# A change to a kernel

A Trainium2 kernel in raw Bass. Each change is traced through the code before it is run; then its result is given, and at the end why.

## The inputs

From the reference program:

~~~python
kernel_name = 'mk_adj_ffn_d1_adj_r2_6849b8'
~~~

The reference program's inputs, by name, type and shape:

~~~text
x: float32 [8, 1024, 128]
adj: int32 [1024, 1024]
L0_gnn_W: float32 [128, 128]
L0_gnn_a: float32 [256, 1]
L0_ffn_Wq_pk: float32 [128, 1024]
L0_ffn_pk_keys: float32 [2, 128, 8, 64]
L0_ffn_Wq: float32 [128, 1024]
L0_ffn_keys_table: float32 [131072, 128]
L0_ffn_values_table: float32 [131072, 128]
L0_ffn_Wo: float32 [1024, 128]
~~~

## The kernel

This version passes the check below. Parts that the changes do not touch are left out, as marked.

~~~python
from contextlib import ExitStack
import concourse.bass as bass
from concourse import mybir
ALU = mybir.AluOpType
ACT = mybir.ActivationFunctionType
F32 = mybir.dt.float32
BF16 = mybir.dt.bfloat16
I32 = mybir.dt.int32
U32 = mybir.dt.uint32
AX_X = mybir.AxisListType.X
P = 128
BATCH = 8
N = 1024
TILES = N // P
HEADS = 8
DK = 64
TOPK = 16
NUM_KV = P * P
# ... lines 19 to 25 stand in the diff
TAKEN = -3e38
STAIRS = [(0, 1, 16), (1, 1, 8), (2, 2, 5), (4, 4, 3), (8, 8, 1)]
CAND = sum(i * j for _, i, j in STAIRS)
def gat_and_product_key_attention(nc, x, adj, W, WT, a, WqpkT, keysT, Wq, table, Wo, out):
    with ExitStack() as ctx:
        def sb(name, shape, dt=F32):
            return ctx.enter_context(nc.sbuf_tensor(name, shape, dt))
        def bank(name, shape):
            return ctx.enter_context(nc.psum_tensor(name, shape, F32))
        def sem(name):
# ... lines 36 to 43 stand in the diff
        w_t = sb("w_t", [P, P])
        a_sb = sb("a_sb", [P, 2])
        a_ext = sb("a_ext", [P, P + 1])
        w_dst = sb("w_dst", [P, P])
# ... lines 48 to 50 left out
        wq_cur = sb("wq_cur", [P, P])
        xin = sb("xin", [P, TILES, P])
        hn = sb("hn", [P, N])
        hnT = sb("hnT", [P, N])
        wh = sb("wh", [P, TILES, P + 1])
        dst = sb("dst", [P, N])
# ... lines 57 to 69 left out
        xt = sb("xt", [P, 2, P])
# ... lines 71 to 73 left out
        cand = sb("cand", [P, 2, CAND])
        cleft = sb("cleft", [P, CAND])
        top = sb("top", [P, TOPK])
# ... lines 77 to 89 stand in the diff
        qT = sb("qT", [P, TILES * P])
        prob = sb("prob", [P, N])
        probT = sb("probT", [P, N])
        oT = sb("oT", [P, P])
        nmax = sb("nmax", [P, 1])
# ... lines 95 to 110 stand in the diff
        out_dma = sem("out_dma")
        rows_dma = [sem(f"rows_dma{t}") for t in range(UNITS)]
        consts = sem("consts")
# ... lines 114 to 117 left out
        pk_copied = sem("pk_copied")
# ... lines 119 to 124 left out
        hnT_copied = sem("hnT_copied")
        wh_mm = sem("wh_mm")
        wh_copied = sem("wh_copied")
        dst_mm = sem("dst_mm")
        dst_copied = sem("dst_copied")
# ... lines 130 to 132 left out
        g_tp_copied = sem("g_tp_copied")
        g_mm = sem("g_mm")
        g_neg = sem("g_neg")
# ... lines 136 to 138 left out
        g_xn = sem("g_xn")
        g_xnT = sem("g_xnT")
        g_xnT_copied = sem("g_xnT_copied")
        xt_copied = sem("xt_copied")
        sim_mm = sem("sim_mm")
        sim_read = sem("sim_read")
        wq_copied = sem("wq_copied")
        q_mm = sem("q_mm")
        q_copied = sem("q_copied")
        top_ready = sem("top_ready")
        exp_top = sem("exp_top")
        idx_ready = sem("idx_ready")
        rows_summed = sem("rows_summed")
        diag_ready = sem("diag_ready")
        pw_mm = sem("pw_mm")
        k_tp = sem("k_tp")
        k_copied = sem("k_copied")
        s_mm = sem("s_mm")
        max_ready = sem("max_ready")
        p_exp = sem("p_exp")
        p_tp = sem("p_tp")
        p_copied = sem("p_copied")
        o_mm = sem("o_mm")
        o_copied = sem("o_copied")
        y_mm = sem("y_mm")
        y_added = sem("y_added")
# ... lines 165 to 168 left out
        HALVES = [1 + (t >= 4) for t in range(TILES)]
        HALVES_ALL = sum(HALVES)
        def halves(n, t):
            return n * HALVES_ALL + sum(HALVES[:t])
# ... lines 173 to 178 left out
        def _(sp):
# ... lines 180 to 182 left out
            sp.dma_start(a_sb[:], a).then_inc(in_dma, 16)
            sp.dma_start(wpk_t, WqpkT).then_inc(in_dma, 16)
            sp.dma_start(keys_t, keysT).then_inc(in_dma, 16)
            sp.dma_start(wq[:], Wq.rearrange("p (h n) -> p h n", h=HEADS)).then_inc(in_dma, 16)
            sp.dma_start(wo[:], Wo.rearrange("(h p) n -> p h n", p=P)).then_inc(in_dma, 16)
            sp.dma_start(mask[:].bitcast(I32), adj.rearrange("(t p) n -> p t n", p=P)).then_inc(adj_dma, 16)
            def stores(b):
                for t in range(TILES):
                    sp.wait_ge(y_added, b * HEADS * UNITS + (HEADS - 1) * UNITS + t + 1)
                    sp.sem_inc(sp_mark, 1)
# ... lines 193 to 212 stand in the diff
            nc.gpsimd.affine_select(out=ident[:], in_=ident[:], compare_op=ALU.not_equal, fill=1.0,
                                    base=0, pattern=[[-1, P]], channel_multiplier=1).then_inc(consts, 1)
            nc.gpsimd.affine_select(out=causal[:], in_=causal[:], compare_op=ALU.is_ge, fill=-BIG,
                                    base=0, pattern=[[-1, P]], channel_multiplier=1).then_inc(consts, 1)
            def gathers(t):
                for k in range(TOPK):
                    pool.indirect_dma_start(
                        out=ring[:, t % RING, k, :], out_offset=None, in_=table,
                        in_offset=bass.IndirectOffsetOnAxis(ap=idx[:, t, k:k + 1], axis=0),
                        bounds_check=HEADS * NUM_KV - 1, oob_is_err=True).then_inc(rows_dma[t], 16)
# ... lines 223 to 236 left out
        def _(act):
            def projection(bn):
                act.wait_ge(hvar, bn + 1)
                nc.scalar.activation(rstd[:], mv[:, :, 1], ACT.Sqrt).then_inc(hstd, 1)
                for c in range(2):
                    act.wait_ge(hn_tp, 2 * bn + c + 1)
                    nc.scalar.copy(hnT[:, c * 512:(c + 1) * 512], ps_p[:, c, :]).then_inc(hnT_copied, 1)
                for t in range(TILES):
                    act.wait_ge(wh_mm, TILES * bn + t + 1)
# ... lines 246 to 265 stand in the diff
                               ps_t[:, 1, :]).then_inc(g_xnT_copied, 1)
            def choose_begin(b, a_unit, t):
                if not isinstance(a_unit, int) or a_unit >= 2:
                    act.wait_ge(q_mm, a_unit - 1)
                act.wait_ge(g_xnT_copied, b * TILES + t + 1)
                act.sem_inc(act_mark, 1)
                nc.scalar.copy(xt[:, t % 2, :],
                               xnT[:, bass.ds(b % 2, 1), t * P:(t + 1) * P].rearrange("p o n -> p (o n)")) \
# ... lines 274 to 280 stand in the diff
                                     accum_out=ewsum[:, 0:1]).then_inc(exp_top, 1)
            def query_weights(h, heads_done):
                act.wait_ge(q_mm, heads_done * UNITS)
                act.sem_inc(act_mark, 1)
                nc.scalar.copy(wq_cur[:], wq[:, bass.ds(h, 1), :].rearrange("p o n -> p (o n)")) \
# ... lines 286 to 293 stand in the diff
                act.wait_ge(k_tp, n * UNITS + t + 1)
                nc.scalar.copy(kT[:, t * P:(t + 1) * P], ps_t[:, 0, :]).then_inc(k_copied, 1)
            def attend(n, t):
                cols = (t + 1) * P
                act.wait_ge(max_ready, n * UNITS + t + 1)
                nc.scalar.activation(prob[:, 0:cols], ps_s[:, 0:cols], ACT.Exp, bias=nmax[:, 0:1],
                                     accum_out=psum_row[:, 0:1]).then_inc(p_exp, 1)
                for c in range(HALVES[t]):
                    m = min(512, cols - 512 * c)
                    act.wait_ge(p_tp, halves(n, t) + c + 1)
                    nc.scalar.copy(probT[:, c * 512:c * 512 + m], ps_p[:, c, 0:m]).then_inc(p_copied, 1)
                act.wait_ge(o_mm, n * UNITS + t + 1)
                nc.scalar.copy(oT[:], oT_ps).then_inc(o_copied, 1)
            for g in range(4):
                act.wait_ge(pk_mm, g + 1)
                nc.scalar.copy(pk[:].rearrange("p h s n -> p (h s n)")[:, g * 512:(g + 1) * 512],
                               ps_p[:, g % 2, :]).then_inc(pk_copied, 1)
            act.wait_ge(aux_mm, 1)
            nc.scalar.copy(w_ext[:, P:P + 1], wh_ps[:, 0:1]).then_inc(aux_copied, 1)
            nc.scalar.copy(w_dst[:], wh_ps[:, 1:P + 1]).then_inc(aux_copied, 1)
# ... lines 314 to 342 stand in the diff
            last = BATCH - 1
            with act.Fori(0, HEADS - 1) as h:
                head(last, h, last * HEADS + h, False, True)
            head(last, HEADS - 1, BATCH * HEADS - 1, False, False)
# ... lines 347 to 358 stand in the diff
                    ins.then_inc(hn_tp, 1)
                for t in range(TILES):
                    pe.wait_ge(hnT_copied, 2 * bn + t // 4 + 1)
                    if t:
                        pe.wait_ge(wh_copied, TILES * bn + t)
                    else:
                        pe.wait_ge(g_neg, TILES * bn)
                        pe.wait_ge(aux_copied, 2)
# ... lines 367 to 389 stand in the diff
                for j in range(TILES):
# ... lines 391 to 417 stand in the diff
                ins.then_inc(pw_mm, 1)
# ... lines 419 to 431 stand in the diff
                    m = min(512, cols - 512 * c)
                    nc.tensor.matmul(ps_s[:, c * 512:c * 512 + m], q, kT[:, c * 512:c * 512 + m],
                                     start=True, stop=(c < HALVES[t] - 1))
                nc.tensor.matmul(ps_s[:, t * P:cols], ident[:], causal[:], start=False, stop=True) \
                    .then_inc(s_mm, 1)
# ... lines 437 to 461 stand in the diff
            pe.wait_ge(in_dma, 7 * 16)
            for g in range(4):
                if g >= 2:
                    pe.wait_ge(pk_copied, g - 1)
                for j in range(4):
                    m = 4 * g + j
                    ins = nc.tensor.matmul(ps_p[:, g % 2, j * P:(j + 1) * P], wpk_t[:, m, :], keys_t[:, m, :],
                                           start=True, stop=True)
                ins.then_inc(pk_mm, 1)
            pe.wait_ge(a_ready, 2)
# ... lines 472 to 498 stand in the diff
            last = BATCH - 1
            with pe.Fori(0, HEADS - 1) as h:
# ... lines 501 to 503 left out
        def _(dve):
            steps = [0]
            def step(ins):
                steps[0] += 1
                ins.then_inc(dve_step, 1)
                return steps[0]
            def after(count):
                dve.wait_ge(dve_step, count)
# ... lines 512 to 515 left out
            def projection(bn):
                dve.wait_ge(x_dma, 16 * (bn + 1))
                for t in range(TILES):
                    c = step(nc.vector.bn_stats(stat[:, t, :], xin[:, t, :]))
                after(c)
                for t in range(TILES):
                    c = step(nc.vector.bn_aggr(mv[:, t, :], stat[:, t, :]))
                after(c)
                nc.vector.tensor_scalar(mv[:, :, 1], mv[:, :, 1], EPS, None, ALU.add).then_inc(hvar, 1)
                dve.wait_ge(hstd, bn + 1)
                c = step(nc.vector.reciprocal(rstd[:], rstd[:]))
                after(c)
                dve.wait_ge(g_mm, TILES * bn)
# ... lines 529 to 536 stand in the diff
                dve.wait_ge(g_exp, g)
                c = step(nc.vector.tensor_tensor(edge[:], dst[:], m, ALU.add))
# ... lines 539 to 547 left out
                after(c1)
                c1 = step(nc.vector.tensor_scalar(row[:, R_NM:R_NM + 1], row[:, R_M0:R_M0 + 1], -1.0, None, ALU.mult))
# ... lines 550 to 555 stand in the diff
                dve.wait_ge(g_mm, g + 1)
                c = step(nc.vector.tensor_scalar(hp[:], wh_ps[:, 0:P], row[:, R_RECIP:R_RECIP + 1], None, ALU.mult))
                after(c)
                nc.vector.tensor_scalar(hneg[:], hp[:], 0.0, None, ALU.min).then_inc(g_neg, 1)
                xrow = xin[:, bass.ds(it, 1), :].rearrange("p o n -> p (o n)")
# ... lines 561 to 566 stand in the diff
                after(c)
                c = step(nc.vector.bn_stats(gstat[:], x1[:]))
                if not first:
                    dve.wait_ge(out_dma, 16 * TILES * (bn - 1))
                c1 = step(nc.vector.tensor_scalar(
                    acc[:, bass.ds(bn % 2, 1), bass.ds(it * P, P)].rearrange("p o n -> p (o n)"),
                    x1[:], 0.0, None, ALU.add))
                after(c)
# ... lines 575 to 580 stand in the diff
                dve.wait_ge(g_xnT, g)
                nc.vector.tensor_scalar(xn[:], x1[:], gmv[:, 0:1], row[:, R_RSTD:R_RSTD + 1],
                                        ALU.subtract, ALU.mult).then_inc(g_xn, 1)
            row_sum = [0]
            def add_row(n, t, k):
# ... lines 586 to 605 stand in the diff
                for s in range(2):
                    after(m[s])
                    m[s] = step(nc.vector.match_replace(left[:, s, :], side[:, s, 0, 0:8], sim[s], TAKEN))
                for s in range(2):
                    step(nc.vector.max_index(sidx[:, s, 0:8], side[:, s, 0, 0:8], sim[s]))
                for s in range(2):
                    after(m[s])
                    m[s] = step(nc.vector.max(side[:, s, 0, 8:16], left[:, s, :]))
                for s in range(2):
                    after(m[s])
                    m[s] = step(nc.vector.max_index(sidx[:, s, 8:16], side[:, s, 0, 8:16], left[:, s, :]))
                after(m[0])
                hrow = head_row[:, bass.ds(h, 1)]
                c = step(nc.vector.tensor_scalar(side[:, 0, 1, :], sidx[:, 0, :], hrow, None, ALU.add))
                after(m[1])
                nc.vector.tensor_scalar(side[:, 1, 1, :], sidx[:, 1, :], float(P), None, ALU.mult) \
                    .then_inc(sim_read, 1)
                return c
            def choose_sums(n, t, a_unit, c, add):
# ... lines 625 to 637 left out
                c = step(nc.vector.max(top[:, 0:8], cand[:, 0, :]))
                add(n, t, PE_ROWS + 3)
# ... lines 640 to 674 stand in the diff
            dve.wait_ge(in_dma, 7 * 16)
            nc.vector.tensor_copy(a_ext[:, 0:1], a_sb[:, 0:1]).then_inc(a_ready, 1)
            nc.vector.tensor_copy(a_ext[:, 1:P + 1], a_sb[:, 1:2].broadcast_to([P, P])).then_inc(a_ready, 1)
            projection(0)
            dve.wait_ge(adj_dma, 16)
            for t in range(TILES):
# ... lines 681 to 688 stand in the diff
            clear_steps()
            def row_max(n, t):
                dve.wait_ge(s_mm, n * UNITS + t + 1)
                nc.vector.tensor_reduce(nmax[:], ps_s[:, 0:(t + 1) * P], AX_X, ALU.max, negate=True) \
                    .then_inc(max_ready, 1)
            def add_head(b, n, t):
                u = n * UNITS + t
                dve.wait_ge(p_exp, u + 1)
                c = step(nc.vector.reciprocal(rz[:], psum_row[:]))
                after(c)
                dve.wait_ge(y_mm, u + 1)
# ... lines 700 to 729 stand in the diff
                    head(b, h, b * HEADS + h, True, True)
            last = BATCH - 1
# ... lines 732 to 734 left out
def kernel(x, adj, L0_gnn_W, L0_gnn_a, L0_ffn_Wq_pk, L0_ffn_pk_keys, L0_ffn_Wq, L0_ffn_keys_table,
# ... lines 736 to 741 left out
    ins = {
# ... lines 743 to 758 left out
~~~

## The check

Each version is built for the chip and then run in the instruction-level simulator with its race detector on. The run must end, and the outputs must be finite and agree with the reference within bounds. A version can fail by a data race, a semaphore race, a deadlock, NaN or inf, wrong values, a read of memory that it has not written, or a refusal by the build. The simulator fills memory that was never written with NaN and refuses most reads of bytes that still belong to an earlier tile.

## Change 1, to the kernel above

~~~diff
--- before.py
+++ after.py
@@ -19,7 +19,7 @@
 KV = 2 * P
 RING = 4
 UNITS = TILES
-PE_ROWS = 6
+PE_ROWS = 8
 EPS = 1e-5
 ALPHA = 0.2
 BIG = 1e30
@@ -36,8 +36,8 @@
             return ctx.enter_context(nc.semaphore(name))
         ident = sb("ident", [P, P])
         causal = sb("causal", [P, P])
-        rank_u = sb("rank_u", [P, CAND], U32)
-        rank = sb("rank", [P, CAND], BF16)
+        rank_u = sb("rank_u", [P, CAND, TOPK], U32)
+        rank = sb("rank", [P, CAND, TOPK], BF16)
         head_row = sb("head_row", [P, HEADS])
         mask = sb("mask", [P, TILES, N])
         w_ext = sb("w_ext", [P, P + 1])
@@ -77,13 +77,14 @@
         ntop = sb("ntop", [P, 1])
         pos = sb("pos", [P, TOPK], U32)
         posb = sb("posb", [P, TOPK], BF16)
-        is_at = sb("is_at", [P, TOPK, CAND], BF16)
-        hot = sb("hot", [P, TOPK, CAND])
+        is_at = sb("is_at", [P, CAND, TOPK], BF16)
+        hot = sb("hot", [P, CAND, TOPK])
         ew = sb("ew", [P, TOPK])
         ewsum = sb("ewsum", [P, 2])
         wgt = sb("wgt", [P, UNITS, TOPK])
         idx = sb("idx", [P, UNITS, TOPK], U32)
         ring = sb("ring", [P, RING, TOPK, KV])
+        part = sb("part", [P, KV])
         kv = sb("kv", [P, TILES, KV])
         diag = sb("diag", [P, PE_ROWS, P])
         kT = sb("kT", [P, TILES * P])
@@ -95,16 +96,16 @@
         psum_row = sb("psum_row", [P, 1])
         rz = sb("rz", [P, 1])
         R_MAX, R_M0, R_NM, R_SUM, R_RECIP, R_STD, R_RSTD = range(7)
-        ps_sim = bank("ps_sim", [P, 2, KV])
-        ps_t = bank("ps_t", [P, 4, P])
-        ps_q = bank("ps_q", [P, 4, P])
+        ps_sim = bank("ps_sim", [P, KV])
+        ps_t = bank("ps_t", [P, 3, P])
+        ps_w = bank("ps_w", [P, 4 * P])
         ps_s = bank("ps_s", [P, N])
         ps_p = bank("ps_p", [P, 2, 4 * P])
-        ps_o = bank("ps_o", [P, 4 * P])
-        pw_ps = ps_q[:, 1:3, :].rearrange("p a b -> p (a b)")
-        oT_ps = ps_o[:, 0:P]
-        y_ps = ps_o[:, P:2 * P]
-        wh_ps = ps_o[:, 2 * P:3 * P + 1]
+        ps_o = bank("ps_o", [P, 2, P])
+        pw_ps = ps_w[:, 0:KV]
+        wh_ps = ps_w[:, KV:KV + P + 1]
+        oT_ps = ps_o[:, 0, :]
+        y_ps = ps_o[:, 1, :]
         in_dma = sem("in_dma")
         adj_dma = sem("adj_dma")
         x_dma = sem("x_dma")
@@ -193,20 +194,23 @@
                     src = acc[:, bass.ds(b % 2, 1), t * P:(t + 1) * P].rearrange("p o n -> p (o n)")
                     dst_ = out[bass.ds(b, 1), t * P:(t + 1) * P, :].rearrange("o p n -> (o p) n")
                     sp.dma_start(dst_, src).then_inc(out_dma, 16)
-            with sp.Fori(0, BATCH - 1) as b:
-                sp.wait_ge(g_neg, (b + 1) * TILES)
-                sp.wait_ge(g_xn, (b + 1) * TILES)
+            def load(b):
+                sp.wait_ge(g_xn, b * TILES)
                 sp.sem_inc(sp_mark, 1)
-                sp.dma_start(xin[:], x[bass.ds(b + 1, 1)].rearrange("o (t p) d -> (o p) t d", p=P)) \
+                sp.dma_start(xin[:], x[bass.ds(b, 1)].rearrange("o (t p) d -> (o p) t d", p=P)) \
                     .then_inc(x_dma, 16)
-                stores(b)
+            load(1)
+            with sp.Fori(2, BATCH) as b:
+                load(b)
+                stores(b - 2)
+            stores(BATCH - 2)
             stores(BATCH - 1)
             sp.wait_ge(out_dma, BATCH * TILES * 16)
         @block.gpsimd
         def _(pool):
             nc.gpsimd.memset(ident[:], 0.0).then_inc(consts, 1)
             nc.gpsimd.memset(causal[:], 0.0).then_inc(consts, 1)
-            nc.gpsimd.iota(rank_u[:], pattern=[[1, CAND]], base=0, channel_multiplier=0).then_inc(consts, 1)
+            nc.gpsimd.iota(rank_u[:], pattern=[[1, CAND], [0, TOPK]], base=0, channel_multiplier=0).then_inc(consts, 1)
             for h in range(HEADS):
                 nc.gpsimd.memset(head_row[:, h:h + 1], float(h * NUM_KV)).then_inc(consts, 1)
             pool.wait_ge(consts, 3 + HEADS)
@@ -246,20 +250,22 @@
                     nc.scalar.copy(wh[:, t, :], wh_ps).then_inc(wh_copied, 1)
                 for c in range(2):
                     act.wait_ge(dst_mm, 2 * bn + c + 1)
-                    nc.scalar.copy(dst[:, c * 512:(c + 1) * 512], ps_s[:, c * 512:(c + 1) * 512]) \
-                        .then_inc(dst_copied, 1)
-            def graph_row(bn, it):
-                g = bn * TILES + it
+                    nc.scalar.copy(dst[:, c * 512:(c + 1) * 512], ps_p[:, c, :]).then_inc(dst_copied, 1)
+            def graph_exp(g):
                 act.wait_ge(g_edge, g + 1)
                 nc.scalar.activation(hn[:], edge[:], ACT.Exp, bias=row[:, R_NM:R_NM + 1],
                                      accum_out=row[:, R_SUM:R_SUM + 1]).then_inc(g_exp, 1)
+            def graph_copy(g):
                 for c in range(2):
                     act.wait_ge(g_tp, 2 * g + c + 1)
                     nc.scalar.copy(hnT[:, c * 512:(c + 1) * 512], ps_p[:, c, :]).then_inc(g_tp_copied, 1)
+            def graph_elu(g):
                 act.wait_ge(g_neg, g + 1)
                 nc.scalar.activation(hneg[:], hneg[:], ACT.Exp).then_inc(g_elu, 1)
+            def graph_sqrt(g):
                 act.wait_ge(g_var, g + 1)
                 nc.scalar.activation(row[:, R_STD:R_STD + 1], row[:, R_STD:R_STD + 1], ACT.Sqrt).then_inc(g_std, 1)
+            def graph_keep(bn, it, g):
                 act.wait_ge(g_xnT, g + 1)
                 act.sem_inc(act_mark, 1)
                 nc.scalar.copy(xnT[:, bass.ds(bn % 2, 1), bass.ds(it * P, P)].rearrange("p o n -> p (o n)"),
@@ -274,7 +280,7 @@
                     .then_inc(xt_copied, 1)
             def choose_query(a_unit, t):
                 act.wait_ge(q_mm, a_unit + 1)
-                nc.scalar.mul(qT[:, t * P:(t + 1) * P], ps_q[:, 0, :], float(P) ** -0.5).then_inc(q_copied, 1)
+                nc.scalar.mul(qT[:, t * P:(t + 1) * P], ps_t[:, 2, :], float(P) ** -0.5).then_inc(q_copied, 1)
             def choose_softmax(a_unit):
                 act.wait_ge(top_ready, a_unit + 1)
                 nc.scalar.activation(ew[:], top[:], ACT.Exp, bias=ntop[:, 0:1],
@@ -286,8 +292,7 @@
                     .then_inc(wq_copied, 1)
             def diagonals(n, t):
                 act.wait_ge(pw_mm, n * UNITS + t)
-                if t == 0:
-                    act.wait_ge(idx_ready, (n + 1) * UNITS)
+                act.wait_ge(idx_ready, n * UNITS + t + 1)
                 for k in range(PE_ROWS):
                     nc.scalar.mul(diag[:, k, :], ident[:], wgt[:, t, k:k + 1]).then_inc(diag_ready, 1)
             def attend_begin(n, t):
@@ -314,29 +319,61 @@
             act.wait_ge(in_dma, 7 * 16)
             nc.scalar.copy(wq_cur[:], wq[:, 0, :]).then_inc(wq_copied, 1)
             projection(0)
+            graph_exp(0)
+            graph_copy(0)
             for it in range(TILES):
-                graph_row(0, it)
+                graph_elu(it)
+                if it < TILES - 1:
+                    graph_exp(it + 1)
+                graph_sqrt(it)
+                graph_keep(0, it, it)
+                if it < TILES - 1:
+                    graph_copy(it + 1)
                 choose_begin(0, it, it)
+                choose_softmax(it)
                 choose_query(it, it)
-                choose_softmax(it)
-            def head(b, h, n, graph, ahead):
-                if ahead:
+            choose_begin(0, UNITS, 0)
+            diagonals(0, 0)
+            query_weights(1, 1)
+            def head(b, h, n, graph, ahead, first=False):
+                if ahead and not first:
                     query_weights((h + 1) % HEADS, n + 1)
                 for t in range(UNITS):
-                    if t == 4 and graph:
-                        graph_row(b + 1, h)
-                    if ahead:
-                        choose_begin(b + (h + 1) // HEADS, (n + 1) * UNITS + t, t)
-                    diagonals(n, t)
+                    if graph:
+                        g = n + TILES
+                        if t == 1:
+                            graph_exp(g)
+                        if t == 2:
+                            graph_copy(g)
+                        if t == 4:
+                            graph_elu(g)
+                        if t == 5:
+                            graph_sqrt(g)
+                        if t == 6:
+                            graph_keep(b + 1, h, g)
                     if t:
                         attend(n, t - 1)
+                    elif not first:
+                        attend(n - 1, UNITS - 1)
+                    if t < UNITS - 1:
+                        diagonals(n, t + 1)
+                    elif ahead:
+                        diagonals(n + 1, 0)
                     if ahead:
+                        t1 = (t + 1) % UNITS
+                        n1 = n + 1 + (t + 1) // UNITS
+                        choose_begin(n1 // HEADS if graph else BATCH - 1, n1 * UNITS + t1, t1)
                         choose_softmax((n + 1) * UNITS + t)
                     attend_begin(n, t)
                     if ahead:
                         choose_query((n + 1) * UNITS + t, t)
-                attend(n, UNITS - 1)
-            with act.Fori(0, BATCH - 1) as b:
+                if not ahead:
+                    attend(n, UNITS - 1)
+            projection(1)
+            head(0, 0, 0, True, True, True)
+            with act.Fori(1, HEADS) as h:
+                head(0, h, h, True, True)
+            with act.Fori(1, BATCH - 1) as b:
                 projection(b + 1)
                 with act.Fori(0, HEADS) as h:
                     head(b, h, b * HEADS + h, True, True)
@@ -347,12 +384,14 @@
         @block.tensor
         def _(pe):
             def projection(bn):
+                if not isinstance(bn, int):
+                    pe.wait_ge(p_copied, halves((bn - 1) * HEADS, 0) - HALVES[-1])
+                elif bn:
+                    pe.wait_ge(g_tp_copied, 2 * TILES)
+                else:
+                    pe.wait_ge(pk_copied, 4)
                 for c in range(2):
                     pe.wait_ge(hn_ready, TILES * bn + 4 * c + 4)
-                    if not isinstance(bn, int):
-                        pe.wait_ge(p_copied, (bn - 1) * HEADS * HALVES_ALL)
-                    else:
-                        pe.wait_ge(pk_copied, 4)
                     for j in range(4):
                         t = 4 * c + j
                         ins = nc.tensor.transpose(ps_p[:, c, j * P:(j + 1) * P], hn[:, t * P:(t + 1) * P], ident[:])
@@ -367,23 +406,16 @@
                     nc.tensor.matmul(wh_ps, hnT[:, t * P:(t + 1) * P], w_ext[:], start=True, stop=True) \
                         .then_inc(wh_mm, 1)
                 for c in range(2):
-                    if not isinstance(bn, int):
-                        pe.wait_ge(p_exp, (bn - 1) * HEADS * UNITS)
-                    nc.tensor.matmul(ps_s[:, c * 512:(c + 1) * 512], w_dst[:], hnT[:, c * 512:(c + 1) * 512],
+                    nc.tensor.matmul(ps_p[:, c, :], w_dst[:], hnT[:, c * 512:(c + 1) * 512],
                                      start=True, stop=True).then_inc(dst_mm, 1)
-            def graph_row(bn, it, n_before):
-                g = bn * TILES + it
+            def graph_transposes(g):
                 pe.wait_ge(g_exp, g + 1)
-                if n_before is None:
-                    pe.wait_ge(hnT_copied, 2)
-                    pe.wait_ge(g_tp_copied, 2 * g)
-                else:
-                    pe.wait_ge(p_copied, halves(n_before, 3))
                 for c in range(2):
                     for j in range(4):
                         t = 4 * c + j
                         ins = nc.tensor.transpose(ps_p[:, c, j * P:(j + 1) * P], hn[:, t * P:(t + 1) * P], ident[:])
                     ins.then_inc(g_tp, 1)
+            def graph_sum(bn, g):
                 pe.wait_ge(wh_copied, TILES * (bn + 1))
                 pe.wait_ge(g_neg, g)
                 pe.wait_ge(g_tp_copied, 2 * g + 2)
@@ -391,27 +423,32 @@
                     ins = nc.tensor.matmul(wh_ps[:, 0:P], hnT[:, j * P:(j + 1) * P], wh[:, j, 0:P],
                                            start=(j == 0), stop=(j == TILES - 1))
                 ins.then_inc(g_mm, 1)
+            def graph_turn(g, queries):
                 pe.wait_ge(g_xn, g + 1)
                 pe.wait_ge(g_xnT_copied, g)
+                pe.wait_ge(q_copied, queries)
                 nc.tensor.transpose(ps_t[:, 1, :], xn[:], ident[:]).then_inc(g_xnT, 1)
             def similarities(h, a_unit, t):
                 pe.wait_ge(xt_copied, a_unit + 1)
-                if not isinstance(a_unit, int) or a_unit >= 2:
-                    pe.wait_ge(sim_read, a_unit - 1)
-                nc.tensor.matmul(ps_sim[:, t % 2, :], xt[:, t % 2, :],
+                pe.wait_ge(sim_read, a_unit)
+                nc.tensor.matmul(ps_sim[:], xt[:, t % 2, :],
                                  pk[:, bass.ds(h, 1), :, :].rearrange("p o s n -> p (o s n)"),
                                  start=True, stop=True).then_inc(sim_mm, 1)
             def query(a_unit, t):
                 pe.wait_ge(q_copied, a_unit)
-                pe.wait_ge(wq_copied, (a_unit - t) // UNITS + 1 if isinstance(a_unit, int) else heads_made[0])
-                nc.tensor.matmul(ps_q[:, 0, :], wq_cur[:], xt[:, t % 2, :], start=True, stop=True) \
+                pe.wait_ge(wq_copied, heads_made[0])
+                nc.tensor.matmul(ps_t[:, 2, :], wq_cur[:], xt[:, t % 2, :], start=True, stop=True) \
                     .then_inc(q_mm, 1)
             heads_made = [1]
-            def weigh(n, t):
+            def weigh(n, t, graph):
                 u = n * UNITS + t
                 pe.wait_ge(rows_dma[t], (n + 1) * TOPK * 16)
                 pe.wait_ge(diag_ready, (u + 1) * PE_ROWS)
                 pe.wait_ge(rows_summed, u)
+                if t == 0:
+                    pe.wait_ge(wh_copied, TILES * batch_made[0])
+                if t == 4 and graph:
+                    pe.wait_ge(g_neg, n + TILES + 1)
                 for k in range(PE_ROWS):
                     ins = nc.tensor.matmul(pw_ps, diag[:, k, :], ring[:, t % RING, k, :],
                                            start=(k == 0), stop=(k == PE_ROWS - 1))
@@ -419,13 +456,13 @@
             def scores(n, t):
                 u = n * UNITS + t
                 pe.wait_ge(rows_summed, u + 1)
-                pe.wait_ge(k_copied, u)
+                pe.wait_ge(q_copied, min((n + 1) * UNITS + t, BATCH * HEADS * UNITS) if isinstance(n, int)
+                           else (n + 1) * UNITS + t)
+                if t == 6:
+                    pe.wait_ge(g_xnT_copied, graph_rows[0])
                 nc.tensor.transpose(ps_t[:, 0, :], kv[:, t, 0:P], ident[:]).then_inc(k_tp, 1)
                 pe.wait_ge(k_copied, u + 1)
-                pe.wait_ge(q_copied, u + 1)
                 pe.wait_ge(p_exp, u)
-                if t == 0:
-                    pe.wait_ge(dst_copied, batch_made[0] * 2)
                 q = qT[:, t * P:(t + 1) * P]
                 cols = (t + 1) * P
                 for c in range(HALVES[t]):
@@ -437,25 +474,25 @@
             batch_made = [1]
             def attend(h, n, t, graph):
                 u = n * UNITS + t
+                first_unit = isinstance(u, int) and u == 0
                 pe.wait_ge(p_exp, u + 1)
                 pe.wait_ge(p_copied, halves(n, t))
-                if t == 3 and graph:
+                if t == 1 and graph:
                     pe.wait_ge(g_tp_copied, graph_rows[0] * 2)
-                if t == 0:
-                    pe.wait_ge(hnT_copied, batch_made[0] * 2)
+                if t == UNITS - 1 or first_unit:
+                    pe.wait_ge(dst_copied, batch_made[0] * 2)
                 for c in range(HALVES[t]):
                     for j in range(4 * c, min(4 * c + 4, t + 1)):
                         ins = nc.tensor.transpose(ps_p[:, c, (j % 4) * P:(j % 4 + 1) * P],
                                                   prob[:, j * P:(j + 1) * P], ident[:])
                     ins.then_inc(p_tp, 1)
-                pe.wait_ge(o_copied, u)
+                pe.wait_ge(y_added, u)
                 pe.wait_ge(p_copied, halves(n, t) + HALVES[t])
                 for j in range(t + 1):
                     ins = nc.tensor.matmul(oT_ps, kv[:, j, P:KV], probT[:, j * P:(j + 1) * P],
                                            start=(j == 0), stop=(j == t))
                 ins.then_inc(o_mm, 1)
                 pe.wait_ge(o_copied, u + 1)
-                pe.wait_ge(y_added, u)
                 nc.tensor.matmul(y_ps, oT[:], wo[:, bass.ds(h, 1), :].rearrange("p o n -> p (o n)"),
                                  start=True, stop=True).then_inc(y_mm, 1)
             graph_rows = [None]
@@ -472,27 +509,51 @@
             nc.tensor.matmul(wh_ps, w_t[:], a_ext[:], start=True, stop=True).then_inc(aux_mm, 1)
             pe.wait_ge(consts, 5 + HEADS)
             projection(0)
+            pe.wait_ge(dst_copied, 2)
+            graph_transposes(0)
+            graph_sum(0, 0)
             for it in range(TILES):
-                graph_row(0, it, None)
+                if it < TILES - 1:
+                    pe.wait_ge(g_tp_copied, 2 * it + 2)
+                    graph_transposes(it + 1)
+                graph_turn(it, it)
                 similarities(0, it, it)
                 query(it, it)
-            def head(b, h, n, graph, ahead):
+                if it < TILES - 1:
+                    graph_sum(0, it + 1)
+            similarities(1, UNITS, 0)
+            def head(b, h, n, graph, ahead, first=False):
                 heads_made[0] = n + 2
                 batch_made[0] = b + 2 if graph else BATCH
+                graph_rows[0] = n + TILES + 1 if graph else BATCH * TILES
                 for t in range(UNITS):
-                    if t == 4 and graph:
-                        graph_row(b + 1, h, n)
-                        graph_rows[0] = n + TILES + 1
-                    if ahead:
-                        similarities((h + 1) % HEADS, (n + 1) * UNITS + t, t)
-                    weigh(n, t)
+                    if graph and t == 3:
+                        pe.wait_ge(rows_summed, n * UNITS + t)
+                        graph_sum(b + 1, n + TILES)
+                    weigh(n, t, graph)
+                    if graph:
+                        if t == 2:
+                            pe.wait_ge(p_copied, halves(n, 1))
+                            graph_transposes(n + TILES)
+                        if t == 6:
+                            graph_turn(n + TILES, (n + 1) * UNITS + t)
                     if t:
                         attend(h, n, t - 1, graph)
+                    elif not first:
+                        attend((h + HEADS - 1) % HEADS, n - 1, UNITS - 1, graph)
                     scores(n, t)
                     if ahead:
                         query((n + 1) * UNITS + t, t)
-                attend(h, n, UNITS - 1, graph)
-            with pe.Fori(0, BATCH - 1) as b:
+                        t1 = (t + 1) % UNITS
+                        n1 = n + 1 + (t + 1) // UNITS
+                        similarities(n1 % HEADS, n1 * UNITS + t1, t1)
+                if not ahead:
+                    attend(h, n, UNITS - 1, graph)
+            projection(1)
+            head(0, 0, 0, True, True, True)
+            with pe.Fori(1, HEADS) as h:
+                head(0, h, h, True, True)
+            with pe.Fori(1, BATCH - 1) as b:
                 projection(b + 1)
                 with pe.Fori(0, HEADS) as h:
                     head(b, h, b * HEADS + h, True, True)
@@ -529,8 +590,7 @@
                 for t in range(TILES):
                     nc.vector.tensor_scalar(hn[:, t * P:(t + 1) * P], xin[:, t, :], mv[:, t, 0:1],
                                             rstd[:, t:t + 1], ALU.subtract, ALU.mult).then_inc(hn_ready, 1)
-            def graph_row(bn, it, first):
-                g = bn * TILES + it
+            def graph_edges(bn, it, g):
                 src = wh[:, bass.ds(it, 1), P:P + 1].rearrange("p o n -> p (o n)")
                 m = mask[:, bass.ds(it, 1), :].rearrange("p o n -> p (o n)")
                 dve.wait_ge(dst_copied, 2 * bn + 2)
@@ -550,6 +610,7 @@
                 after(c1)
                 nc.vector.scalar_tensor_tensor(out=edge[:], in0=edge[:], scalar=ALPHA, in1=edge[:],
                                                op0=ALU.mult, op1=ALU.max).then_inc(g_edge, 1)
+            def graph_elu(it, g):
                 dve.wait_ge(g_exp, g + 1)
                 c = step(nc.vector.reciprocal(row[:, R_RECIP:R_RECIP + 1], row[:, R_SUM:R_SUM + 1]))
                 after(c)
@@ -561,6 +622,7 @@
                 c = step(nc.vector.scalar_tensor_tensor(out=x1[:], in0=hp[:], scalar=0.0, in1=xrow,
                                                         op0=ALU.max, op1=ALU.add))
                 after(c)
+            def graph_out(bn, it, g, first):
                 dve.wait_ge(g_elu, g + 1)
                 c = step(nc.vector.scalar_tensor_tensor(out=x1[:], in0=hneg[:], scalar=-1.0, in1=x1[:],
                                                         op0=ALU.add, op1=ALU.add))
@@ -575,6 +637,7 @@
                 c = step(nc.vector.bn_aggr(gmv[:], gstat[:]))
                 after(c)
                 nc.vector.tensor_scalar(row[:, R_STD:R_STD + 1], gmv[:, 1:2], EPS, None, ALU.add).then_inc(g_var, 1)
+            def graph_norm(g):
                 dve.wait_ge(g_std, g + 1)
                 c = step(nc.vector.reciprocal(row[:, R_RSTD:R_RSTD + 1], row[:, R_STD:R_STD + 1]))
                 after(c)
@@ -586,20 +649,21 @@
                 w = wgt[:, t, k:k + 1]
                 rows = ring[:, t % RING, k, :]
                 if k == PE_ROWS:
-                    dve.wait_ge(pw_mm, n * UNITS + t + 1)
-                else:
-                    after(row_sum[0])
-                ins = nc.vector.scalar_tensor_tensor(out=kv[:, t, :], in0=rows, scalar=w,
-                                                     in1=pw_ps if k == PE_ROWS else kv[:, t, :],
-                                                     op0=ALU.mult, op1=ALU.add)
-                if k < TOPK - 1:
-                    row_sum[0] = step(ins)
-                else:
-                    ins.then_inc(rows_summed, 1)
+                    row_sum[0] = step(nc.vector.tensor_scalar(part[:], rows, w, None, ALU.mult))
+                    return
+                after(row_sum[0])
+                row_sum[0] = step(nc.vector.scalar_tensor_tensor(out=part[:], in0=rows, scalar=w, in1=part[:],
+                                                                 op0=ALU.mult, op1=ALU.add))
+            def sum_rows(n, t):
+                dve.wait_ge(pw_mm, n * UNITS + t + 1)
+                if t == 0:
+                    dve.wait_ge(o_mm, n * UNITS)
+                after(row_sum[0])
+                nc.vector.tensor_tensor(kv[:, t, :], part[:], pw_ps, ALU.add).then_inc(rows_summed, 1)
             def no_row(n, t, k):
                 pass
             def choose_sets(h, t, a_unit):
-                sim = [ps_sim[:, t % 2, s * P:(s + 1) * P] for s in range(2)]
+                sim = [ps_sim[:, s * P:(s + 1) * P] for s in range(2)]
                 dve.wait_ge(sim_mm, a_unit + 1)
                 dve.sem_inc(dve_mark, 1)
                 m = [step(nc.vector.max(side[:, s, 0, 0:8], sim[s])) for s in range(2)]
@@ -640,35 +704,31 @@
                 after(c)
                 c = step(nc.vector.match_replace(cleft[:], top[:, 0:8], cand[:, 0, :], TAKEN))
                 step(nc.vector.max_index(pos[:, 0:8], top[:, 0:8], cand[:, 0, :]))
-                add(n, t, PE_ROWS + 4 + 0)
+                add(n, t, PE_ROWS + 4)
                 after(c)
                 c = step(nc.vector.max(top[:, 8:16], cleft[:]))
-                add(n, t, PE_ROWS + 4 + 1)
+                add(n, t, PE_ROWS + 5)
                 after(c)
                 nc.vector.tensor_scalar(ntop[:], top[:, 0:1], -1.0, None, ALU.mult).then_inc(top_ready, 1)
                 c = step(nc.vector.max_index(pos[:, 8:16], top[:, 8:16], cleft[:]))
-                add(n, t, PE_ROWS + 4 + 2)
+                add(n, t, PE_ROWS + 6)
                 after(c)
                 c = step(nc.vector.tensor_copy(posb[:], pos[:]))
-                add(n, t, PE_ROWS + 4 + 3)
-                after(c)
-                c = step(nc.vector.tensor_tensor(
-                    is_at[:], rank[:].unsqueeze(1).broadcast_to([P, TOPK, CAND]),
-                    posb[:].unsqueeze(2).broadcast_to([P, TOPK, CAND]), ALU.is_equal))
-                add(n, t, PE_ROWS + 4 + 4)
-                add(n, t, PE_ROWS + 4 + 5)
-                return c
+                add(n, t, PE_ROWS + 7)
+                after(c)
+                return step(nc.vector.tensor_tensor(
+                    is_at[:], rank[:], posb[:].unsqueeze(1).broadcast_to([P, CAND, TOPK]), ALU.is_equal))
             def choose_rows(t, a_unit, c):
                 after(c)
                 c = step(nc.vector.tensor_tensor(hot[:], is_at[:],
-                                                 cand[:, 1:2, :].broadcast_to([P, TOPK, CAND]), ALU.mult))
+                                                 cand[:, 1, :].unsqueeze(2).broadcast_to([P, CAND, TOPK]), ALU.mult))
                 dve.wait_ge(exp_top, a_unit + 1)
                 c1 = step(nc.vector.reciprocal(ewsum[:, 1:2], ewsum[:, 0:1]))
                 after(c1)
                 step(nc.vector.tensor_scalar(wgt[:, t, :], ew[:], ewsum[:, 1:2], None, ALU.mult))
                 after(c)
                 with nc.allow_low_precision("row numbers, whole and under 2**24"):
-                    nc.vector.tensor_reduce(idx[:, t, :], hot[:], AX_X, ALU.add).then_inc(idx_ready, 1)
+                    nc.vector.tensor_reduce(idx[:, t, :], hot[:].rearrange("p c k -> p k c"), AX_X, ALU.add).then_inc(idx_ready, 1)
             dve.wait_ge(consts, 5 + HEADS)
             step(nc.vector.tensor_copy(rank[:], rank_u[:]))
             step(nc.vector.memset(row[:], 0.0))
@@ -681,8 +741,13 @@
                 c = step(nc.vector.tensor_scalar(mask[:, t, :], mask[:, t, :].bitcast(I32), 0, -BIG,
                                                  ALU.is_le, ALU.mult))
             after(c)
+            graph_edges(0, 0, 0)
             for it in range(TILES):
-                graph_row(0, it, True)
+                graph_elu(it, it)
+                if it < TILES - 1:
+                    graph_edges(0, it + 1, it + 1)
+                graph_out(0, it, it, True)
+                graph_norm(it)
                 c = choose_sets(0, it, it)
                 c = choose_sums(0, it, it, c, no_row)
                 choose_rows(it, it, c)
@@ -700,30 +765,47 @@
                 place = acc[:, bass.ds(b % 2, 1), t * P:(t + 1) * P].rearrange("p o n -> p (o n)")
                 nc.vector.scalar_tensor_tensor(out=place, in0=y_ps, scalar=rz[:, 0:1], in1=place,
                                                op0=ALU.mult, op1=ALU.add).then_inc(y_added, 1)
-            def head(b, h, n, graph, ahead):
+            def head(b, h, n, graph, ahead, first=False):
                 for t in range(UNITS):
-                    u = n * UNITS + t
-                    if t == 4 and graph:
-                        graph_row(b + 1, h, False)
+                    a_unit = (n + 1) * UNITS + t
+                    if ahead:
+                        c = choose_sets((h + 1) % HEADS, t, a_unit)
                     if t:
                         row_max(n, t - 1)
+                    elif not first:
+                        row_max(n - 1, UNITS - 1)
+                    dve.wait_ge(rows_dma[t], (n + 1) * TOPK * 16)
                     if ahead:
-                        c = choose_sets((h + 1) % HEADS, t, (n + 1) * UNITS + t)
-                    dve.wait_ge(rows_dma[t], (n + 1) * TOPK * 16)
-                    if t == 0:
-                        dve.wait_ge(o_mm, u)
-                    if ahead:
-                        c = choose_sums(n, t, (n + 1) * UNITS + t, c, add_row)
-                        choose_rows(t, (n + 1) * UNITS + t, c)
+                        c = choose_sums(n, t, a_unit, c, add_row)
+                        sum_rows(n, t)
+                        choose_rows(t, a_unit, c)
                     else:
                         for k in range(PE_ROWS, TOPK):
                             add_row(n, t, k)
+                        sum_rows(n, t)
                     if t:
                         add_head(b, n, t - 1)
-                row_max(n, UNITS - 1)
-                add_head(b, n, UNITS - 1)
+                    elif not first:
+                        add_head((n - 1) // HEADS, n - 1, UNITS - 1)
+                    if graph:
+                        g = n + TILES
+                        if t == 0:
+                            graph_edges(b + 1, h, g)
+                        if t == 3:
+                            graph_elu(h, g)
+                        if t == 4:
+                            graph_out(b + 1, h, g, first)
+                        if t == 5:
+                            graph_norm(g)
+                if not ahead:
+                    row_max(n, UNITS - 1)
+                    add_head(b, n, UNITS - 1)
                 clear_steps()
-            with dve.Fori(0, BATCH - 1) as b:
+            projection(1)
+            head(0, 0, 0, True, True, True)
+            with dve.Fori(1, HEADS) as h:
+                head(0, h, h, True, True)
+            with dve.Fori(1, BATCH - 1) as b:
                 projection(b + 1)
                 clear_steps()
                 with dve.Fori(0, HEADS) as h:
~~~

### Trace

1. Hunks in order.
 - `PE_ROWS` 6 to 8, so `diag` grows.
 - `rank_u`, `rank`, `is_at` and `hot` become [P, CAND, TOPK]; `part` is new.
 - PSUM: `ps_sim` single, `ps_q` gone, the query goes to `ps_t[:, 2]`, `pw_ps` and `wh_ps` share `ps_w`, `oT_ps` and `y_ps` share `ps_o`, the `dst` matmul moves to `ps_p`.
 - SP: `load(b)` runs ahead of `stores(b-2)`. Pool: the iota gets a zero-step dim.
 - ACT, PE, DVE: `graph_row` is split; `attend` of unit 7 moves to the next head's t=0; similarities and diagonals run one unit ahead; head 0 is peeled.
 - DVE: the rows add into `part`, then `sum_rows`.

2. Space. CAND = 16+8+10+12+8 = 54. Growth per partition is 3240 (`rank_u`) + 1620 (`rank`) + 1024 (`diag`) + 1024 (`part`) = 6908 bytes. Lines 48–50 and 57–69 are left out, so the total cannot be formed. PSUM counted in banks: 1+1+1+2+2+1 = 8. `wh_ps` ends at column 256+129 = 385 of 512. How smaller tensors are placed within banks is not printed and is not assumed to fail.

3. Selection layout. The iota gives value c at [c, k]; `posb...unsqueeze(1)` varies over k and `cand[:, 1, :].unsqueeze(2)` over c. The reduce over "p k c" sums c. Same numbers as before, values up to 53 exact in bf16. The rows added on DVE run k = 8..15: the printed adds are +3..+7, and the first ones lie in left-out lines. `tensor_tensor(kv, part, pw_ps)` has one PSUM input, which the Trainium skill's PSUM page allows.

4. `ps_w` bank: can PE write `pw_ps` while DVE reads `wh_ps`? At t=3 PE waits `rows_summed, n*UNITS + t`, issues `graph_sum`, then `weigh(3)`. DVE reaches `graph_elu` only after `sum_rows(n,3)`, which waited `pw_mm` for t=3. `weigh(4)` waits `g_neg, n + TILES + 1`, which is g+1. `weigh(0)` waits `wh_copied, TILES * batch_made[0]`, 16 for head 0. `projection` follows `scores(n,7)`, which waited the last `rows_summed`. All pairs are ordered.

5. `ps_t` bank: three slots, ACT readers, PE writer. `scores(0,0)` waits `q_copied` 8, all prologue queries. A middle trip t waits (n+1)*8+t, every query before this one. `query` follows `k_copied, u + 1`. `graph_turn` at t=6 waits `q_copied` (n+1)*8+6, and `scores(6)` waits `g_xnT_copied, graph_rows[0]` = n+9. In the last head the `min` gives 512, exactly the queries made. In the prologue, slot 2 is written after `xt_copied`, and `choose_begin` waited `g_xnT_copied`.

6. `ps_p` banks. The dst matmuls come after `hnT_copied` for both halves (t=4). `graph_transposes(0)` follows `dst_copied, 2`. `projection(1)` waits `g_tp_copied` 16; later ones wait all `p_copied` but the two halves of the deferred unit. The deferred `attend` (t==7) or the first unit then waits `dst_copied, batch_made[0] * 2`: 4 in batch 0. At t=2 the transposes wait `p_copied, halves(n, 1)`, and `attend(n,1)` waits 2(n+9) = 2g+2. Closed.

7. `ps_o`: `oT_ps` is written after `y_added, u`, `y_ps` after `o_copied, u + 1`; DVE reads after `y_mm`. `ps_s`: a write waits `p_exp, u`, and that exp followed the row maximum. `ps_sim`: `similarities(A+1)` waits `sim_read, A+1`, whose increment sits behind every read of unit A on the in-order DVE queue.

8. Deferred unit as a cycle? DVE head n, t=0: `choose_sets`, `row_max(n-1,7)`, sums, `sum_rows` waiting `o_mm, n*8`. PE: `weigh(n,0)`, then `attend(n-1,7)`, which waits `y_added` (n-1)*8+7, met by `add_head(n-1,6)` in the previous t=7. ACT runs `attend(n-1,7)` at t=0, its `max_ready` already issued. `weigh(n,0)` uses diagonals made at the previous t=7, whose idx_ready n*8+1 came from the previous head's t=0. No cycle. The same `o_mm` wait keeps `kv` from being overwritten while that matmul reads it.

9. Middle trip, t=1..6. ACT exp at t=1 needs DVE t=0's `graph_edges`; DVE t=0 needs only ACT t=0 softmax and PE's deferred attend. ACT copy at t=2 needs PE transposes at t=2, with `p_copied` from ACT t=1. DVE elu t=3, ACT elu t=4, DVE out t=4, ACT sqrt t=5, DVE norm t=5, PE turn t=6 and ACT keep t=6 each lean on an earlier or same-trip item placed before the wait. Prologue: PE transposes it+1 before turning row it, and ACT runs exp(it+1) before sqrt(it), with `graph_copy(it+1)` after keep. That fits. `hnT` is overwritten only after `graph_elu(it)`'s g_neg wait, hence after the sum.

10. One-ahead bounds. At n=62, t=7, `n1` = 64: `choose_begin` and `similarities` run for a phantom unit 512. ACT waits `q_mm` 511, met by query 510; PE waits `xt_copied` 513 and `sim_read` 512, both met. The result is never read and no later write contends. At h=7, t=6, `choose_begin` needs tile 7 of the new batch, kept just before on ACT at t=6. `xt` reuse: `q_mm, a_unit - 1` covers the unit two back, whose similarity preceded its query.

11. SP. `load(1)` waits `g_xn` 8; dropping `g_neg` is safe, since `xrow` is read and awaited before `g_xn`. `load(2)` waits 16, then `stores(0)`. `graph_out` of batch 2 waits `out_dma` 128 at t=4; `stores(0)` needs `y_added` 64, from the deferred `add_head` at t=0. No deadlock, and `acc` parity is freed in time. Loads 1..7 and stores 0..7 all occur.

12. Small buffers. `psum_row` and `nmax`: exp(u) follows `max_ready`(u), issued after `add_head(u-1)`. `diag` is rewritten after `pw_mm`; counts are 8 per unit on both sides. `part` is rewritten after awaited later steps. `wgt` and `idx` of slot t are rewritten after `pw_mm` and `rows_dma[t]`. `rows_summed` now follows `after(row_sum[0])` and `pw_mm`, so it still covers every reader of the ring slot; the Pool waits are left out. `wq_cur` waits `q_mm` (n+1)*8, and the query waits n+2 copies.

13. Weighing. No fault was followed to an end. The riskiest new access is `pw_ps` beside `wh_ps` in one bank, closed by `pe.wait_ge(g_neg, n + TILES + 1)` and the `rows_summed` wait before `graph_sum`. Residual doubt lies in left-out space and PSUM placement. The forecast is a pass.

Verdict before the run: it passes the check (chance of passing: 80 in 100).

### Result

The version passed the check.

## Why change 1 passed

A near version failed with a data race:

~~~text
PsumBankConflict: PSUM bank conflict (core 0): Activation READ(ps_q) and the earlier PE WRITE(ps_q) both use PSUM bank 2, partitions 0-31, and nothing orders them: the earlier instruction is PE instruction #227 and engine Activation is only synchronized with PE instructions through #218.
Prior Instruction I-3307 :  PE Matmult out=[dt.float32@ps_q_set+128:[[512, 128], [1, 256]]] in=[dt.float32@ring_set+5888:[[16384, 128], [1, 256]], dt.float32@diag_set+896:[[1024, 128], [1, 128]]] start_tensor_calc=False stop_tensor_calc=True tile_size=(128, 128) tile_position=(0, 0)  update:S[pw_mm]++1
[cut]
~~~

From that version to this one (the hunks that bear on the fault; 6 others are left out):

~~~diff
--- before.py
+++ after.py
@@ -97,14 +97,14 @@
         rz = sb("rz", [P, 1])
         R_MAX, R_M0, R_NM, R_SUM, R_RECIP, R_STD, R_RSTD = range(7)
-        ps_sim = bank("ps_sim", [P, 2, KV])
-        ps_t = bank("ps_t", [P, 4, P])
-        ps_q = bank("ps_q", [P, 4, P])
+        ps_sim = bank("ps_sim", [P, KV])
+        ps_t = bank("ps_t", [P, 3, P])
+        ps_w = bank("ps_w", [P, 4 * P])
         ps_s = bank("ps_s", [P, N])
         ps_p = bank("ps_p", [P, 2, 4 * P])
-        ps_o = bank("ps_o", [P, 4 * P])
-        pw_ps = ps_q[:, 1:3, :].rearrange("p a b -> p (a b)")
-        oT_ps = ps_o[:, 0:P]
-        y_ps = ps_o[:, P:2 * P]
-        wh_ps = ps_o[:, 2 * P:3 * P + 1]
+        ps_o = bank("ps_o", [P, 2, P])
+        pw_ps = ps_w[:, 0:KV]
+        wh_ps = ps_w[:, KV:KV + P + 1]
+        oT_ps = ps_o[:, 0, :]
+        y_ps = ps_o[:, 1, :]
         in_dma = sem("in_dma")
         adj_dma = sem("adj_dma")
@@ -278,5 +281,5 @@
             def choose_query(a_unit, t):
                 act.wait_ge(q_mm, a_unit + 1)
-                nc.scalar.mul(qT[:, t * P:(t + 1) * P], ps_q[:, 0, :], float(P) ** -0.5).then_inc(q_copied, 1)
+                nc.scalar.mul(qT[:, t * P:(t + 1) * P], ps_t[:, 2, :], float(P) ** -0.5).then_inc(q_copied, 1)
             def choose_softmax(a_unit):
                 act.wait_ge(top_ready, a_unit + 1)
@@ -421,13 +424,13 @@
                                            start=(j == 0), stop=(j == TILES - 1))
                 ins.then_inc(g_mm, 1)
-            def graph_turn(g):
+            def graph_turn(g, queries):
                 pe.wait_ge(g_xn, g + 1)
                 pe.wait_ge(g_xnT_copied, g)
+                pe.wait_ge(q_copied, queries)
                 nc.tensor.transpose(ps_t[:, 1, :], xn[:], ident[:]).then_inc(g_xnT, 1)
             def similarities(h, a_unit, t):
                 pe.wait_ge(xt_copied, a_unit + 1)
-                if not isinstance(a_unit, int) or a_unit >= 2:
-                    pe.wait_ge(sim_read, a_unit - 1)
-                nc.tensor.matmul(ps_sim[:, t % 2, :], xt[:, t % 2, :],
+                pe.wait_ge(sim_read, a_unit)
+                nc.tensor.matmul(ps_sim[:], xt[:, t % 2, :],
                                  pk[:, bass.ds(h, 1), :, :].rearrange("p o s n -> p (o s n)"),
                                  start=True, stop=True).then_inc(sim_mm, 1)
@@ -435,12 +438,16 @@
                 pe.wait_ge(q_copied, a_unit)
                 pe.wait_ge(wq_copied, heads_made[0])
-                nc.tensor.matmul(ps_q[:, 0, :], wq_cur[:], xt[:, t % 2, :], start=True, stop=True) \
+                nc.tensor.matmul(ps_t[:, 2, :], wq_cur[:], xt[:, t % 2, :], start=True, stop=True) \
                     .then_inc(q_mm, 1)
             heads_made = [1]
-            def weigh(n, t):
+            def weigh(n, t, graph):
                 u = n * UNITS + t
                 pe.wait_ge(rows_dma[t], (n + 1) * TOPK * 16)
                 pe.wait_ge(diag_ready, (u + 1) * PE_ROWS)
                 pe.wait_ge(rows_summed, u)
+                if t == 0:
+                    pe.wait_ge(wh_copied, TILES * batch_made[0])
+                if t == 4 and graph:
+                    pe.wait_ge(g_neg, n + TILES + 1)
                 for k in range(PE_ROWS):
                     ins = nc.tensor.matmul(pw_ps, diag[:, k, :], ring[:, t % RING, k, :],
@@ -450,8 +457,10 @@
                 u = n * UNITS + t
                 pe.wait_ge(rows_summed, u + 1)
-                pe.wait_ge(k_copied, u)
+                pe.wait_ge(q_copied, min((n + 1) * UNITS + t, BATCH * HEADS * UNITS) if isinstance(n, int)
+                           else (n + 1) * UNITS + t)
+                if t == 6:
+                    pe.wait_ge(g_xnT_copied, graph_rows[0])
                 nc.tensor.transpose(ps_t[:, 0, :], kv[:, t, 0:P], ident[:]).then_inc(k_tp, 1)
                 pe.wait_ge(k_copied, u + 1)
-                pe.wait_ge(q_copied, u + 1)
                 pe.wait_ge(p_exp, u)
                 q = qT[:, t * P:(t + 1) * P]
~~~

The easiest place to break is the bank that ACT reads the query from. `diagonals(n, t + 1)` now precedes `choose_query` on ACT, so `diag_ready` releases `weigh(n, t+1)` before the query of trip t is copied. In the kernel before the change, `choose_query` of trip t came before the diagonals of t+1, so the `diag_ready` wait protected the shared `ps_q`.

The near version kept `ps_q[:, 0, :]` for the query and `pw_ps = ps_q[:, 1:3, :]` in one bank. Its message shows this. `diag_set+896` is 7*128, so k=7; `ring_set+5888` is 4096+7*256, ring slot 1. That is the last `weigh` matmul at t=1 or 5, unordered with an ACT read of `ps_q`, likely the preceding trip's `choose_query`.

Here `ps_w` holds `pw_ps` and the query reads `ps_t[:, 2, :]`. The shared `ps_t` is guarded in `scores` by `pe.wait_ge(q_copied, ...)` ahead of its transpose, and in `graph_turn` by `pe.wait_ge(q_copied, queries)`. `wh_ps`, now beside `pw_ps`, is guarded by the `wh_copied` and `g_neg` waits in `weigh`.

The rule comes from the message and the PSUM skill page: two engines on one bank and quadrant must be ordered even at disjoint columns.

On a chip. No chip run of this version is shown, and a pass in the simulator leaves that open.

The trace in hindsight. The forecast was right. Step 5 decided it: every `ps_t` write waits for the ACT query reads, recounted as 8 for `scores(0,0)` and 512 in the last head. Step 4 closes the new `ps_w` sharing.

Step 9 is false in "DVE t=0 needs only ACT t=0 softmax and PE's deferred attend": `sum_rows(n, 0)` also waits `pw_mm` n*8+1 from `weigh(n, 0)`, `choose_sets` waits `sim_mm`, and `rows_dma[0]` comes from Pool. No cycle follows, since `weigh(n, 0)` comes earlier in PE order and its diagonals were issued in ACT's previous trip.

Steps 2, 3 and 12 leaned on left-out lines; the pass settles space, PSUM placement and the Pool waits for the simulator.

To carry over. When diagonals or other producer work is hoisted ahead of a PSUM read on the same engine, recheck which wait ordered that read against the next matmul into its bank, including matmuls at disjoint columns.
